# A change to a kernel

A Trainium2 kernel in raw Bass. Each change is traced through the code before it is run; then its result is given, and at the end why.

## The inputs

The reference program's inputs, by name, type and shape:

~~~text
x: float32 [2, 512, 144]
cond_1152: float32 [2, 144]
L0_cond_W_qkv: float32 [144, 432]
L0_cond_b_qkv: float32 [432]
L0_cond_W_proj: float32 [144, 144]
L0_cond_b_proj: float32 [144]
L0_cond_W_fc1: float32 [144, 576]
L0_cond_b_fc1: float32 [576]
L0_cond_W_fc2: float32 [576, 144]
L0_cond_b_fc2: float32 [144]
L0_cond_W_ada: float32 [144, 864]
L0_cond_b_ada: float32 [864]
L1_cond_qkv_w: float32 [144, 432]
L1_cond_qkv_b: float32 [432]
L1_cond_proj_w: float32 [144, 144]
L1_cond_proj_b: float32 [144]
L1_cond_fc1_w: float32 [144, 576]
L1_cond_fc1_b: float32 [576]
L1_cond_fc2_w: float32 [576, 144]
L1_cond_fc2_b: float32 [144]
L1_cond_ada_w: float32 [144, 864]
L1_cond_ada_b: float32 [864]
L2_cond_P: float32 [144, 64]
L2_cond_W: float32 [2016, 144]
L2_cond_b: float32 [2016]
L3_cond_w_adaln: float32 [144, 864]
L3_cond_b_adaln: float32 [864]
L3_cond_w_qkv: float32 [144, 432]
L3_cond_b_qkv: float32 [432]
L3_cond_w_proj: float32 [144, 144]
L3_cond_b_proj: float32 [144]
L3_cond_w_gate: float32 [144, 4]
L3_cond_w1: float32 [4, 144, 576]
L3_cond_b1: float32 [4, 576]
L3_cond_w2: float32 [4, 576, 144]
L3_cond_b2: float32 [4, 144]
~~~

## The kernel

This version passes the check below. Parts that the changes do not touch are left out, as marked.

~~~python
from contextlib import ExitStack
import concourse.bass as bass
from concourse import mybir
from concourse.alu_op_type import AluOpType as ALU
F32 = mybir.dt.float32
F32R = mybir.dt.float32r
ACT = mybir.ActivationFunctionType
AX = mybir.AxisListType
RED = bass.bass_isa.ReduceOp
B, L, C = 2, 512, 144
T = B * L // 128
H, D = 16, 9
FF = 4 * C
E = 4
NL = 3
TAIL = C - 128
ROT = 64
GR = 4
NG = H // GR
EPS = 1e-6
MC = [(0, 128), (128, 128), (256, 128), (384, 128), (512, 64)]
QC, KC, VC, PC, W1C = 0, 512, 1024, 1184, 1328
COLS = [W1C + FF, W1C + FF, W1C + E * FF + E]
GC = W1C + E * FF
NSQ = 16
TAYLOR = 12
# ... lines 27 to 29 left out
UNITS = 4 * B * NG
def unit_of(v):
# ... lines 32 to 40 stand in the diff
            return ctx.enter_context(nc.sbuf_tensor(name, shape, dt))
        def sem(name):
            return ctx.enter_context(nc.semaphore(name))
        psum = ctx.enter_context(nc.psum_tensor("psum", [128, 8, 512], F32))
# ... lines 45 to 50 left out
        tA = sb("tA", [128, B * L])
        tB = sb("tB", [96, B * L], F32R)
# ... lines 53 to 55 left out
        k_tmp = sb("k_tmp", [128, 512])
        q2 = sb("q2", [128, 2, 512], F32R)
# ... lines 58 to 64 stand in the diff
        oT = sb("oT", [128, 2, 512])
        tBf = oT[:].rearrange("p s q -> p (s q)")
        rden = sb("rden", [128, 16])
        G = sb("G", [128, B, 5, 512])
        Gf = G[:].rearrange("p b m q -> p (b m q)")
        adaA = [Gf[:, 2368 * s:2368 * s + 1184] for s in range(2)]
        adaB = [Gf[0:17, 2368 * s + 1184:2368 * s + 2368] for s in range(2)]
        skA, skB = ws[:, 0:4096], ws[0:17, 4096:8192]
        hq = Gf[:, 0:T * 3 * C].rearrange("p (t c) -> p t c", t=T)
        prod = [ws[:, k * H * H * D:(k + 1) * H * H * D] for k in range(3)]
        hden = ws[:, 6912:6912 + T * H].rearrange("p (t h) -> p t h", t=T)
        hmax = ws[:, 7040:7040 + 2 * H].rearrange("p (t h) -> p t h", t=2)
        tmp = sb("tmp", [128, 4, 2 * C])
        acc = tmp[:].rearrange("p n c -> p (n c)").rearrange("p (t c) -> p t c", c=C)
# ... lines 79 to 84 stand in the diff
        srepB = sb("srepB", [17, B, 128])
        mod = sb("mod", [128, NL, 4, 2, B])
        gates = sb("gates", [128, NL, B, 2 * C])
# ... lines 88 to 92 left out
        sgn = sb("sgn", [ROT, ROT])
        thr = sb("thr", [128, NSQ])
        eye2 = sb("eye2", [128, 2 * ROT])
        skew = sb("skew", [128, ROT])
        skp = sb("skp", [128, 2, ROT])
        n1 = sb("n1", [128, 2])
# ... lines 99 to 101 left out
        QA = sb("QA", [128, 2, C])
# ... lines 103 to 122 left out
        cw = sb("cw", [128, T, E])
        den = sb("den", [128, T])
        filled = [sem(f"bank{k}_filled") for k in range(8)]
# ... lines 126 to 135 stand in the diff
        wb_done = sem("wb_done")
        xe_nat = sem("xe_nat")
# ... lines 138 to 143 left out
        x_done = sem("x_done")
        x_final = sem("x_final")
        norm_max = sem("norm_max")
        rm_init = sem("rm_init")
        rm_less_one = sem("rm_less_one")
        rowsum = sem("rowsum")
# ... lines 150 to 159 left out
        hprod_done = sem("hprod_done")
        hs_done = sem("hs_done")
        hp_done = sem("hp_done")
        ho_done = sem("ho_done")
        head_norm = sem("head_norm")
# ... lines 165 to 167 left out
        pool_step = sem("pool_step")
# ... lines 169 to 172 left out
        def full(eng, job):
            k, n = use[job]
            eng.wait_ge(filled[k], n)
# ... lines 176 to 178 left out
        def evacuated(eng, job):
            k, n = use[job]
            eng.wait_ge(drained[k], n)
# ... lines 182 to 186 left out
        def _(pe):
            def claim(job, k):
                if uses[k]:
                    pe.wait_ge(drained[k], uses[k])
                uses[k] += 1
                use[job] = (k, uses[k])
                return psum[:, k, :]
            def tail_mm(o, lhsT, rhs, stop=True):
# ... lines 195 to 219 stand in the diff
                o = claim(("expm", k), EXPM_BANK)
                if k:
                    evacuated(pe, ("expm", k - 1))
                for b in range(B):
                    rows = slice(64 * b, 64 * b + 64)
                    for s in range(2):
                        left = skp[rows, s, :] if k < TAYLOR else Rm[rows, 1 - s, :]
                        last = pe.matmul(o[rows, s * ROT:(s + 1) * ROT], left, Rm[rows, s, :], start=True, stop=True)
                last.then_inc(filled[EXPM_BANK], 1)
            def reflect_row(i):
                if i:
                    pe.wait_ge(basis_updated, i)
                o = claim(("house", i), 7)
                pe.matmul(o[:, 0:C - i], ident[0:ROT, i:i + 1].broadcast_to([ROT, 128]), QA[0:ROT, 0, i:C],
                          start=True, stop=True).then_inc(filled[7], 1)
            def subspace_map():
                pe.wait_ge(basis_updated, ROT)
                o = claim("UT", 6)
                pe.transpose(o[0:ROT, 0:64], QA[64:128, 0, 0:ROT], ident[64:128, 64:128])
                pe.transpose(o[0:ROT, 64:C], QA[0:80, 1, 0:ROT], ident[0:80, 0:80]).then_inc(filled[6], 1)
# ... lines 240 to 242 left out
                for b in range(B):
                    rows = slice(64 * b, 64 * b + 64)
                    last = pe.matmul(o[rows, 0:C], Rm[rows, 1, :], UTx[rows, 0:C], start=True, stop=True)
                last.then_inc(filled[6], 1)
                evacuated(pe, "RU")
                for b in range(B):
                    o = claim(("MA", b), 6)
                    rows = slice(64 * b, 64 * b + 64)
                    pe.matmul(o[:, 0:C], UTx[rows, 0:128], RU[rows, :], start=True, stop=True)
# ... lines 252 to 262 stand in the diff
                    o = claim(("tA", s, half), 2 * half)
                    for j in range(4):
                        last = pe.transpose(o[:, j * 128:(j + 1) * 128], xe[:, 4 * half + j, 0:128], ident[:])
                    last.then_inc(filled[2 * half], 1)
                    o = claim(("tB", s, half), 2 * half + 1)
# ... lines 268 to 273 stand in the diff
            def token_major(name, s, wa, wb, width, banks):
                for pair in range(T // 2):
                    if pair % 2 == 0:
                        ready(s, pair // 2)
                    k = banks[pair % len(banks)]
                    o = claim((*name, pair), k)
                    for j in range(2):
                        tok = slice((2 * pair + j) * 128, (2 * pair + j + 1) * 128)
                        pe.matmul(o[:, j * width:(j + 1) * width], tA[:, tok], wa(pair // 2), start=True, stop=False)
                        last = tail_mm(o[:, j * width:(j + 1) * width], tB[:, tok], wb(pair // 2))
                    last.then_inc(filled[k], 1)
            def st_mm(n, i, kb, half):
# ... lines 286 to 288 left out
                for s in range(2):
                    last = pe.matmul(psum[:, 2 * half + s, :], km[:, i % 3, 2 * s + half, kb * 128:(kb + 1) * 128],
                                     q2[:, i % 2, :], start=True, stop=True)
                last.then_inc(filled[2 * half], 1)
# ... lines 293 to 304 left out
            def mx_mm(n, i, qt, j):
                for c in ((0, 2, 1, 3)[j],):
                    k = 4 + j % 2
                    o = claim(("mx", n, i, qt, c), k)
                    pe.matmul(o, q1[:, i % 2, qt * 128:(qt + 1) * 128], km[:, i % 3, c, :],
                              start=True, stop=True).then_inc(filled[k], 1)
                    for step in row_steps(n, (i * 4 + qt) * 4 + j):
                        reflect_row(step)
            def mt_mm(n, i):
                pe.wait_ge(mt_done, 2 * (n // 2 * 8 + i + 1))
                o = claim(("mt", n, i), 7)
                for qt in range(4):
                    last = pe.transpose(o[:, qt * 128:(qt + 1) * 128], mt[:, i % 2, qt * 128:(qt + 1) * 128], ident[:])
                last.then_inc(filled[7], 1)
            def ot_mm(n, i):
                evacuated(pe, ("pv", n, i))
                o = claim(("ot", n, i), 7)
                for qt in range(4):
                    last = pe.transpose(o[:, qt * 128:(qt + 1) * 128], oT[:, i % 2, qt * 128:(qt + 1) * 128], ident[:])
                last.then_inc(filled[7], 1)
            def hidden(n, e, b, s):
                ready(s, b)
                for m, (c0, w) in enumerate(MC):
# ... lines 328 to 335 stand in the diff
                for pair in range(2):
                    k = 4 + (2 * b + pair) % 4
                    o = claim(("f2", n, e, 2 * b + pair), k)
                    for j in range(2):
# ... lines 340 to 356 stand in the diff
                    evacuated(pe, ("v", n, pair))
                if n == 2:
                    pe.wait_ge(preset, 12)
                for u in range(UNITS + SCORES_AFTER + 2):
                    g, part = divmod(u, 4)
# ... lines 362 to 366 left out
                    for half in range(2):
# ... lines 368 to 378 left out
                        elif part in (1, 2) and g + 1 < B * NG:
                            qk_mm(n, s, g + 1, part == 1)
                        if maxima:
                            mx_mm(n, *maxima, 2 * half + 1)
# ... lines 383 to 390 stand in the diff
                        b, v = divmod(j, 4)
                        if v == 0:
# ... lines 393 to 417 stand in the diff
                for e in range(E if n == NL - 1 else 1):
                    for b in range(B):
# ... lines 420 to 423 left out
                if n == 1:
                    to_features(6)
                    subspace_map()
                    pe.wait_ge(m_done, 2)
# ... lines 428 to 457 stand in the diff
                             x[:, 2 * pair:2 * pair + 2, :]).then_inc(stored, 16)
            sp.wait_ge(stored, 16 * (T // 2))
        @block.vector
        def _(dve):
# ... lines 462 to 466 left out
            dve.memset(mt[:], 0.0).then_inc(preset, 1)
            dve.memset(xe[:], 0.0).then_inc(preset, 1)
            dve.wait_ge(preset, 2)
            for k in range(3):
                at = 128 + 32 * k + TAIL
                dve.memset(xe[:, :, at:at + 1], 1.0).then_inc(preset, 1)
            dve.memset(UTx[:], 0.0).then_inc(preset, 1)
            dve.memset(tiny[:], 1e-15)
            dve.memset(power[:, 0:T], -0.5).then_inc(preset, 1)
            dve.memset(power[:, T:T + 1], 0.5).then_inc(preset, 1)
            dve.wait_ge(preset, 8)
# ... lines 478 to 486 left out
            dve.tensor_copy(srepB[:], cB[:, 3, :].unsqueeze(2).broadcast_to([17, B, 128])).then_inc(silu_done, 1)
            def ada_vectors(n):
                v = full(dve, ("ada", n))[:, 0:16].rearrange("p (k a b) -> p k a b", k=4, a=2)
                for kind in range(4):
# ... lines 491 to 501 stand in the diff
                ins.then_inc(empty("skew"), 1)
                evacuated(dve, "skew")
                dve.tensor_reduce(n1[:, 0:1], skew[:], AX.X, ALU.add, apply_absolute_value=True).then_inc(rowsum, 1)
            def exponential_start():
                dve.wait_ge(norm_max, 1)
# ... lines 507 to 515 left out
                dve.tensor_copy(Rm_flat, eye2[:]).then_inc(rm_init, 1)
            def exponential(k):
                job = ("expm", k)
                if k >= TAYLOR:
# ... lines 520 to 522 left out
                    dve.tensor_scalar(Rk_flat, Rm_flat, sq[:, 1, sk:sk + 1], None, ALU.mult).then_inc(kept_done, 1)
# ... lines 524 to 533 left out
            def reflect_dots(i):
                dve.wait_ge(vrow_ready, i + 1)
                if i:
                    dve.wait_ge(basis_updated, i)
                for c in range(2):
                    ins = dve.tensor_tensor_reduce(out=junk[:, c, i:C], in0=QA[:, c, i:C], in1=vrow[:, i:C], scale=1.0,
                                                   scalar=0.0, op0=ALU.mult, op1=ALU.add, accum_out=dots[:, c:c + 1])
                ins.then_inc(dots_done, 1)
            def reflect_update(i):
                dve.wait_ge(reflector_done, i + 1)
                beta, den = qs[:, 3:4], qs[:, 4:5]
                dve.reciprocal(den, den)
                then(dve.scalar_tensor_tensor(ucol[:], QA[:, :, i], beta, dots[:], ALU.mult, ALU.subtract))
                then(dve.tensor_scalar(ucol[:], ucol[:], den, -1.0, ALU.mult, ALU.mult))
                for c in range(2):
                    ins = dve.scalar_tensor_tensor(QA[:, c, i:C], vrow[:, i:C], ucol[:, c:c + 1], QA[:, c, i:C], ALU.mult, ALU.add)
                ins.then_inc(basis_updated, 1)
            def subspace_map():
                o = full(dve, "UT")
                dve.tensor_copy(UTx[0:64, 0:C], o[0:ROT, 0:C])
                dve.tensor_copy(UTx[64:128, 0:C], o[0:ROT, 0:C]).then_inc(empty("UT"), 1)
# ... lines 555 to 560 left out
                for b in range(B):
                    job = ("MA", b)
                    o = full(dve, job)
                    dve.tensor_copy(MA[:, b, :], o[:, 0:C])
                    dve.tensor_copy(MB[:, b, :], o[0:96, C:2 * C])
# ... lines 566 to 577 stand in the diff
                    ins = dve.bn_stats(stats[:, tt, :], x[:, tt, :])
                then(ins)
                for tt in range(T):
                    ins = dve.bn_aggr(mv[:, tt, :], stats[:, tt, :])
                then(ins)
                dve.tensor_scalar(vare[:], mv[:, :, 1], EPS, None, ALU.add).then_inc(var_done, 1)
                norms[0] += 1
                dve.wait_ge(rstd_done, norms[0])
                for tt in range(T):
                    dve.tensor_scalar(xe[:, tt, 0:C], x[:, tt, :], mv[:, tt, 0:1], rstd[:, tt:tt + 1],
                                      ALU.subtract, ALU.mult).then_inc(xe_nat, 1)
            def mains(s, n, kind):
                for half in range(2):
                    job = ("tA", s, half)
                    o = full(dve, job)
                    dst, o = by_quarters(tA[:, half * L:(half + 1) * L], s), in_order(o, s)
                    if kind is None:
                        ins = dve.tensor_copy(dst, o)
                    else:
# ... lines 597 to 602 stand in the diff
                    job = (*name, pair)
                    o = full(dve, job)
                    if sent[0] >= 4:
                        dve.wait_ge(x_done, sent[0] - 3)
                    gt = gates[:, n, pair // 2, which * C:(which + 1) * C].unsqueeze(1).broadcast_to([128, 2, C])
                    dve.tensor_tensor(tmp[:, sent[0] % 4, :].rearrange("p (j c) -> p j c", j=2),
                                      o[:, 0:2 * C].rearrange("p (j c) -> p j c", j=2), gt, ALU.mult).then_inc(empty(job), 1)
                    sent[0] += 1
            def normalised(n, i):
# ... lines 612 to 616 left out
                dst = xe[:, 4 * b:4 * b + 4, g * GR * D:(g + 1) * GR * D].rearrange("p q (c d) -> p q c d", c=GR)
                rd = rden[:].rearrange("p (q c) -> p q c", q=4)
                for qt in range(4):
                    ins = dve.tensor_tensor(dst[:, qt], heads[:, qt, :, 0:D], rd[:, qt].unsqueeze(2).broadcast_to([128, GR, D]), ALU.mult)
# ... lines 621 to 655 left out
                normalised(n, B * NG - 1)
                dve.wait_ge(empty(("ot", n, B * NG - 1)), use[("ot", n, B * NG - 1)][1])
# ... lines 658 to 673 stand in the diff
                        dve.wait_ge(hp_done, t1 + 1)
                        dve.tensor_reduce(hden[:, t1], S, AX.X, ALU.add)
                        pv = prod[2].rearrange("p (h d k) -> p h d k", h=H, d=D)
                        vv = hq[:, t1, 2 * C:3 * C].rearrange("p (k d) -> p d k", k=H)
                        if t1:
# ... lines 679 to 688 stand in the diff
                    dst = xe[:, 4 * b:4 * b + 4, 0:C]
                    for u in range(4):
                        for hh in range(4):
                            fr, to = slice(32 * u, 32 * u + 32), slice(32 * hh, 32 * hh + 32)
                            src = hO[fr, 4 * b:4 * b + 4, :].rearrange("p v (g h d) -> p h g v d", h=4, d=D)[:, hh]
                            rd = hden[fr, 4 * b:4 * b + 4, :].rearrange("p v (g h) -> p h g v", h=4)[:, hh]
                            d = dst[to, :, 4 * u * D:4 * (u + 1) * D].rearrange("p g (v d) -> p g v d", v=4)
                            ins = dve.tensor_tensor(d, src, rd.unsqueeze(3).broadcast_to([32, 4, 4, D]), ALU.mult)
                    ins.then_inc(head_norm, 1)
                dve.wait_ge(head_norm, B)
                dve.memset(G[64:65, :, 4, :], 1.0).then_inc(preset, 1)
# ... lines 700 to 709 stand in the diff
                    attention(n)
                mains(s + 1, n, None)
                gated(("proj", n), n, 0)
# ... lines 713 to 724 stand in the diff
                    dve.tensor_copy(lg[:].rearrange("p t e -> p (t e)"), o[:, 0:T * E]).then_inc(empty("logits"), 1)
                    evacuated(dve, "logits")
# ... lines 727 to 735 left out
                    dve.tensor_tensor(cw[:], lg[:], m1[:].unsqueeze(2).broadcast_to([128, T, E]), ALU.subtract).then_inc(lg_ready, 1)
# ... lines 737 to 741 left out
                    for e in range(E):
                        for pair in range(T // 2):
                            job = ("f2", n, e, pair)
                            o = full(dve, job)
                            for j in range(2):
# ... lines 747 to 749 left out
                                else:
                                    ins = dve.scalar_tensor_tensor(acc[:, tt, :], o[:, j * C:(j + 1) * C], cw[:, tt, e:e + 1],
# ... lines 752 to 759 left out
                if n == 1:
# ... lines 761 to 764 left out
                    for pair in range(T // 2):
# ... lines 766 to 768 left out
                        ins = dve.tensor_tensor(xs, xs, o[:, 0:2 * C], ALU.add).then_inc(empty(job), 1)
                    evacuated(dve, job)
        @block.scalar
        def _(act):
# ... lines 773 to 775 left out
            def reflect_row(i):
                job = ("house", i)
                o = full(act, job)
                if i:
                    act.wait_ge(basis_updated, i)
                act.activation(vrow[:, i:C], o[:, 0:C - i], ACT.Copy).then_inc(vrow_ready, 1)
                act.activation(vsq[:, i:C], o[:, 0:C - i], ACT.Square, bias=tiny[:], accum_out=qs[:, 0:1]).then_inc(empty(job), 1)
            def tails(s, n, kind):
                for half in range(2):
                    job = ("tB", s, half)
                    o = full(act, job)
                    for dst, rows in ((tB, slice(0, 96)), (tBf, slice(32, 64))):
                        d, r = by_quarters(dst[rows, half * L:(half + 1) * L], s), in_order(o[rows, :], s)
                        if kind is None:
                            ins = act.activation(d, r, ACT.Copy)
                        else:
                            ins = act.activation(d, r, ACT.Identity, scale=mod[rows, n, kind + 1, 1, half:half + 1],
                                                 bias=mod[rows, n, kind, 1, half:half + 1])
                    ins.then_inc(empty(job), 1)
# ... lines 795 to 807 left out
            def attention(n):
# ... lines 809 to 816 left out
                for u in range(UNITS + SCORES_AFTER + 2):
                    g, part = divmod(u, 4)
                    scores = unit_of(u - SCORES_AFTER)
                    for pr in range(2):
                        if scores:
# ... lines 822 to 824 left out
                            act.activation(Pb[:, buf], psum[:, 2 * pr:2 * pr + 2, :], ACT.Exp,
                                           scale=float(D) ** -0.5).then_inc(empty(job), 1)
# ... lines 827 to 833 left out
                    if part in (1, 2) and g + 1 < B * NG:
                        high(n, g + 1, part == 1)
            def heads():
# ... lines 837 to 859 stand in the diff
                func = ACT.Gelu if n == 1 else ACT.Gelu_apprx_tanh
                for e in range(E if n == NL - 1 else 1):
                    for b in range(B):
                        for m, (c0, w) in enumerate(MC):
# ... lines 864 to 869 stand in the diff
        def _(pool):
            raised = {}
            def signal(ins, s):
                raised[s.name] = raised.get(s.name, 0) + 1
                ins.then_inc(s, 1)
                pool.wait_ge(s, raised[s.name])
            halves = [0]
            def tail_copies(half, job=None):
                if job == "heads":
                    pool.wait_ge(head_norm, half + 1)
                elif job:
                    evacuated(pool, job)
                else:
                    halves[0] += 1
                    pool.wait_ge(xe_nat, 4 * halves[0])
                rows = xe[:, 4 * half:4 * half + 4, :]
                for k in range(1, 3):
                    at = 128 + 32 * k
                    signal(pool.tensor_copy(rows[:, :, at:at + TAIL], rows[:, :, 128:C]), xe_dup)
            def tail_lows(s):
                for half in range(2):
                    evacuated(pool, ("tB", s, half))
                    cols = slice(half * L, (half + 1) * L)
                    signal(pool.tensor_tensor(tB[32:64, cols], tBf[32:64, cols], tB[32:64, cols].bitcast(F32),
                                       ALU.subtract), tB_done)
# ... lines 895 to 907 left out
            def rstds():
                norms[0] += 1
                pool.wait_ge(var_done, norms[0])
                signal(pool.tensor_tensor(rstd[:], vare[:], power[:, 0:T], ALU.pow), rstd_done)
# ... lines 912 to 918 left out
            def attention(n):
                masks(n, 0)
                for u in range(UNITS + 1):
                    g, part = divmod(u, 4)
# ... lines 923 to 926 left out
                    for m in range(4):
                        for step in row_steps(n, 4 * u + m, DOTS_AT):
                            reflector(step)
                    if u == 28:
# ... lines 931 to 948 stand in the diff
                pool.wait_ge(vrow_ready, i + 1)
# ... lines 950 to 952 left out
                evacuated(pool, ("house", i))
                signal(pool.tensor_tensor(root, sigma, power[:, T:T + 1], ALU.pow), pool_step)
                signal(pool.tensor_scalar(beta, sign2, 1.0, root, ALU.add, ALU.mult), pool_step)
# ... lines 956 to 971 stand in the diff
                    attention(n)
                tail_lows(s + 1)
                add_to_x(("proj", n))
                rstds()
# ... lines 976 to 984 stand in the diff
                    for half in range(2):
                        tail_copies(half)
                    tail_lows(6)
def constants():
# ... lines 989 to 1001 left out
    sgn = np.triu(np.ones((ROT, ROT), np.float32), 1) - np.tril(np.ones((ROT, ROT), np.float32), -1)
    eye2 = np.tile(np.eye(ROT, dtype=np.float32), (2, 2))
# ... lines 1004 to 1050 left out
    for n, ((wq, bq, wp, bp, wa, ba), (w1, b1, w2, b2)) in enumerate(zip(names, ffs)):
# ... lines 1052 to 1073 left out
    aug = np.zeros((256, C), np.float32)
# ... lines 1075 to 1088 left out
~~~

## The check

Each version is built for the chip and then run in the instruction-level simulator with its race detector on. The run must end, and the outputs must be finite and agree with the reference within bounds. A version can fail by a data race, a semaphore race, a deadlock, NaN or inf, wrong values, a read of memory that it has not written, or a refusal by the build. The simulator fills memory that was never written with NaN and refuses most reads of bytes that still belong to an earlier tile. The race detector takes semaphore waits and drains, with what follows from them, as order. Queue order serves between TensorE's matmuls and transposes, except in the row-tile case below; on another engine it does not order a compute instruction's write after an earlier compute instruction's read, whatever the distance. It also counts as data races, when nothing orders them, two engines on one PSUM bank and 32-partition quadrant, reads included; two matmuls from different row tiles of one tiling mode into one bank and quadrant; and two Pool instructions in which different Q7 cores both read or both write the same 16 partitions, the cores being counted from each operand's start partition. A wait on an engine's compute instruction covers its earlier compute instructions. Most reads of SBUF or PSUM bytes last written under another tensor's name are refused, padding included.

## Change 1, to the kernel above

~~~diff
--- before.py
+++ after.py
@@ -32,9 +32,14 @@
     return divmod(v, 4) if 0 <= v < UNITS else None
 ROW_PERIOD, ROW_AT, DOTS_AT, UPDATE_AT = 4, 2, 3, 5
 ROWS_IN_ATTENTION = (8 * 16 - UPDATE_AT - 1) // ROW_PERIOD + 1
+FIRST_ROWS = ROT - ROWS_IN_ATTENTION - 2 * T
+HEADS_ROW = ROT - 2 * T
 def row_steps(n, m, at=ROW_AT):
     step, off = divmod(m - at, ROW_PERIOD)
-    return [step] if n == 0 and off == 0 and 0 <= step < ROWS_IN_ATTENTION else []
+    return [FIRST_ROWS + step] if n == 0 and off == 0 and 0 <= step < ROWS_IN_ATTENTION else []
+def expm_steps(j):
+    each = -(-(TAYLOR + NSQ) // (T + 1))
+    return range(each * j, min(each * (j + 1), TAYLOR + NSQ))
 def build(nc, t, out):
     with ExitStack() as ctx:
         def sb(name, shape, dt=F32):
@@ -58,7 +63,6 @@
         ws = sb("ws", [128, 8192])
         Vh = ws[:, 0:4096].rearrange("p (t h d) -> p t h d", t=T, h=H)
         Pb = ws[:, 4096:8192].rearrange("p (n s q) -> p n s q", n=4, s=2)
-        raw = ws[:, 4096:8192]
         mt = sb("mt", [128, 2, 512])
         nmx = sb("nmx", [128, 2, 16])
         mhi = sb("mhi", [128, 2, 16], F32R)
@@ -79,6 +83,11 @@
         WA = sb("WA", [128, COLS[2]])
         WB = sb("WB", [96, COLS[2]], F32R)
         W2 = sb("W2", [128, E, 5, C])
+        WAs = [WA, sb("WA1", [128, COLS[1]]), WA]
+        WBs = [WB, sb("WB1", [96, COLS[1]], F32R), WB]
+        W2s = [W2, sb("W21", [128, 1, 5, C]), W2]
+        spare = W2[:, 1:E].rearrange("p e m c -> p (e m c)")
+        raws = [spare, spare, ws[:, 4096:8192]]
         cA = sb("cA", [128, 4, B])
         cB = sb("cB", [17, 4, B])
         srepA = sb("srepA", [128, B, 128])
@@ -126,10 +135,13 @@
         drained = [sem(f"bank{k}_drained") for k in range(8)]
         const_in = sem("const_in")
         ada_in = [sem(f"ada{n}_in") for n in range(NL)]
-        wa_in = sem("wa_in")
-        raw_in = sem("raw_in")
+        wa_in = [sem(f"weights{n}_in") for n in range(NL)]
+        raw_in = [sem(f"tail_weights{n}_in") for n in range(NL)]
+        wb_high = sem("wb_high")
         skew_in = sem("skew_in")
         x_in = sem("x_in")
+        sgn_in = sem("sgn_in")
+        basis_in = sem("basis_in")
         preset = sem("preset")
         silu_exp = sem("silu_exp")
         silu_done = sem("silu_done")
@@ -195,25 +207,29 @@
                 return pe.matmul(o, lhsT, rhs, start=False, stop=stop)
             def ada_vectors(n):
                 pe.wait_ge(ada_in[n], 32)
-                o = claim(("ada", n), 7)
+                o = claim(("ada", n), 6)
                 for kind in range(4):
                     for ab, (c0, m) in enumerate(((0, 128), (128, 96))):
                         at = (kind * 2 + ab) * B
                         c = kind * 224 + c0
                         pe.matmul(o[0:m, at:at + B], adaA[n % 2][:, c:c + m], cA[:, 3, :], start=True, stop=False)
                         last = tail_mm(o[0:m, at:at + B], adaB[n % 2][:, c:c + m], cB[:, 3, :])
-                last.then_inc(filled[7], 1)
+                last.then_inc(filled[6], 1)
+            def gate_vectors(n):
                 for b in range(B):
-                    o = claim(("gate", n, b), 7)
+                    o = claim(("gate", n, b), 6)
                     pe.matmul(o[:, 0:2 * C], srepA[:, b, :], adaA[n % 2][:, 896:1184], start=True, stop=False)
-                    tail_mm(o[:, 0:2 * C], srepB[:, b, :], adaB[n % 2][:, 896:1184]).then_inc(filled[7], 1)
-            def generators():
-                pe.wait_ge(skew_in, 32)
-                o = claim("skew", 3)
-                for j in range(ROT):
+                    tail_mm(o[:, 0:2 * C], srepB[:, b, :], adaB[n % 2][:, 896:1184]).then_inc(filled[6], 1)
+            def generators(part):
+                if part == 0:
+                    pe.wait_ge(skew_in, 32)
+                    claim("skew", 5)
+                o = psum[:, 5, :]
+                for j in range(ROT // 8 * part, ROT // 8 * (part + 1)):
                     pe.matmul(o[0:ROT, 2 * j:2 * j + 2], skA[:, j * ROT:(j + 1) * ROT], cA[:, 3, :], start=True, stop=False)
                     last = tail_mm(o[0:ROT, 2 * j:2 * j + 2], skB[:, j * ROT:(j + 1) * ROT], cB[:, 3, :])
-                last.then_inc(filled[3], 1)
+                if part == 7:
+                    last.then_inc(filled[5], 1)
             def exponential(k):
                 if k == 0:
                     pe.wait_ge(rm_init, 1)
@@ -252,11 +268,6 @@
                     pe.matmul(o[0:96, C:2 * C], UTx[rows, 128:224], RU[rows, :], start=True, stop=True).then_inc(filled[6], 1)
             pe.wait_ge(const_in, 16 * 7)
             pe.wait_ge(silu_done, 1)
-            ada_vectors(0)
-            generators()
-            ada_vectors(1)
-            ada_vectors(2)
-            pe.wait_ge(x_in, 64)
             def to_features(s):
                 for half in range(2):
                     pe.wait_ge(xe_dup, 2 * (2 * s + half + 1))
@@ -268,6 +279,24 @@
                     for j in range(4):
                         last = pe.transpose(o[0:96, j * 128:(j + 1) * 128], xe[:, 4 * half + j, 128:224], ident[:])
                     last.then_inc(filled[2 * half + 1], 1)
+            for i in range(FIRST_ROWS):
+                if i == 0:
+                    pe.wait_ge(basis_in, 16)
+                    pe.wait_ge(const_in, 16 * 7)
+                reflect_row(i)
+                if i == 0:
+                    pe.wait_ge(silu_done, 1)
+                    ada_vectors(0)
+                if i == 1:
+                    gate_vectors(0)
+                if i == 3:
+                    to_features(0)
+                if 4 <= i < 12:
+                    generators(i - 4)
+                if i in (12, 14):
+                    ada_vectors(i // 2 - 5)
+                if i in (13, 15):
+                    gate_vectors(i // 2 - 5)
             def ready(s, half):
                 evacuated(pe, ("tA", s, half))
                 pe.wait_ge(tB_done, 2 * s + half + 1)
@@ -328,8 +357,8 @@
                     k = m % 4
                     o = claim(("f1", n, e, b, m), k)
                     c = W1C + e * FF + c0
-                    pe.matmul(o[0:w, :], WA[:, c:c + w], tA[:, b * L:(b + 1) * L], start=True, stop=False)
-                    tail_mm(o[0:w, :], WB[:, c:c + w], tB[:, b * L:(b + 1) * L]).then_inc(filled[k], 1)
+                    pe.matmul(o[0:w, :], WAs[n][:, c:c + w], tA[:, b * L:(b + 1) * L], start=True, stop=False)
+                    tail_mm(o[0:w, :], WBs[n][:, c:c + w], tB[:, b * L:(b + 1) * L]).then_inc(filled[k], 1)
             def back(n, e, b):
                 for m in range(1, 5):
                     evacuated(pe, ("f1", n, e, b, m))
@@ -340,17 +369,17 @@
                         tok = slice((2 * pair + j) * 128, (2 * pair + j + 1) * 128)
                         for m, (c0, w) in enumerate(MC):
                             w += m == 4
-                            last = pe.matmul(o[:, j * C:(j + 1) * C], G[0:w, b, m, tok], W2[0:w, e, m, :],
+                            last = pe.matmul(o[:, j * C:(j + 1) * C], G[0:w, b, m, tok], W2s[n][0:w, e, m, :],
                                              start=(m == 0), stop=(m == 4))
                     last.then_inc(filled[k], 1)
             def qk_mm(n, s, i, part):
                 b, g = divmod(i, NG)
                 o = claim(("qk", n, i, part), 7)
                 c = (QC, KC)[part] + g * 128
-                pe.matmul(o, WA[:, c:c + 128], tA[:, b * L:(b + 1) * L], start=True, stop=False)
-                tail_mm(o, WB[:, c:c + 128], tB[:, b * L:(b + 1) * L]).then_inc(filled[7], 1)
+                pe.matmul(o, WAs[n][:, c:c + 128], tA[:, b * L:(b + 1) * L], start=True, stop=False)
+                tail_mm(o, WBs[n][:, c:c + 128], tB[:, b * L:(b + 1) * L]).then_inc(filled[7], 1)
             def attention_mm(n, s):
-                token_major(("v", n), s, lambda b: WA[:, VC:VC + 160], lambda b: WB[:, VC:VC + 160], 160, [4, 5, 6, 7])
+                token_major(("v", n), s, lambda b, n=n: WAs[n][:, VC:VC + 160], lambda b, n=n: WBs[n][:, VC:VC + 160], 160, [4, 5, 6, 7])
                 qk_mm(n, s, 0, 1)
                 qk_mm(n, s, 0, 0)
                 for pair in range(T // 2):
@@ -383,8 +412,9 @@
                 ot_mm(n, B * NG - 1)
             for n in range(NL):
                 s = [0, 3, 7][n]
-                to_features(s)
-                pe.wait_ge(wa_in, 32 * (n + 1))
+                if n:
+                    to_features(s)
+                pe.wait_ge(wa_in[n], 32)
                 pe.wait_ge(wb_done, n + 1)
                 if n == 1:
                     for j in range(T):
@@ -393,25 +423,27 @@
                             ready(s, b)
                         o = claim(("hqkv", j), j)
                         tok = slice(j * 128, (j + 1) * 128)
-                        pe.matmul(o[:, 0:3 * C], tA[:, tok], WA[:, 0:3 * C], start=True, stop=False)
-                        tail_mm(o[:, 0:3 * C], tB[:, tok], WB[:, 0:3 * C]).then_inc(filled[j], 1)
-                    for k in range(TAYLOR + NSQ):
-                        exponential(k)
+                        pe.matmul(o[:, 0:3 * C], tA[:, tok], WAs[n][:, 0:3 * C], start=True, stop=False)
+                        tail_mm(o[:, 0:3 * C], tB[:, tok], WBs[n][:, 0:3 * C]).then_inc(filled[j], 1)
+                    reflect_row(HEADS_ROW)
+                    for j in range(T + 1):
+                        for i in (HEADS_ROW + 2 * j + 1, HEADS_ROW + 2 * j + 2):
+                            if i < ROT:
+                                reflect_row(i)
+                        for k in expm_steps(j):
+                            exponential(k)
                 else:
                     attention_mm(n, s)
                 to_features(s + 1)
-                token_major(("proj", n), s + 1, lambda b: WA[:, PC:PC + C], lambda b: WB[:, PC:PC + C], C, [4, 5, 6, 7])
+                token_major(("proj", n), s + 1, lambda b, n=n: WAs[n][:, PC:PC + C], lambda b, n=n: WBs[n][:, PC:PC + C], C, [4, 5, 6, 7])
                 to_features(s + 2)
-                if n == 0:
-                    for i in range(ROWS_IN_ATTENTION, ROT):
-                        reflect_row(i)
                 if n == NL - 1:
                     o = claim("logits", 7)
                     for tt in range(T):
                         ready(s + 2, tt // 4)
                         tok = slice(tt * 128, (tt + 1) * 128)
-                        pe.matmul(o[:, tt * E:(tt + 1) * E], tA[:, tok], WA[:, GC:GC + E], start=True, stop=False)
-                        last = tail_mm(o[:, tt * E:(tt + 1) * E], tB[:, tok], WB[:, GC:GC + E])
+                        pe.matmul(o[:, tt * E:(tt + 1) * E], tA[:, tok], WAs[n][:, GC:GC + E], start=True, stop=False)
+                        last = tail_mm(o[:, tt * E:(tt + 1) * E], tB[:, tok], WBs[n][:, GC:GC + E])
                     last.then_inc(filled[7], 1)
                 if n == 1:
                     pe.wait_ge(preset, 11)
@@ -428,30 +460,40 @@
                     token_major(("rot",), 6, lambda b: MA[:, b, :], lambda b: MB[:, b, :], C, [4, 5, 6, 7])
         @block.sync
         def _(sp):
+            sp.dma_start(QA[:], t["aug"]).then_inc(basis_in, 16)
             for name, dst in (("ident", ident[:]), ("neg_lo", neg_lo[:]), ("silu_fix", silu_fix[:]), ("tri", tri[:]),
                               ("condA", cA[:, 0, :]), ("condB", cB[:, 0, :]), ("thr", thr[:])):
                 sp.dma_start(dst, t[name]).then_inc(const_in, 16)
-            for n in range(NL):
-                if n == 2:
-                    for b in range(B):
-                        evacuated(sp, ("gate", 0, b))
+            def vectors(n):
                 sp.dma_start(adaA[n % 2], ada_h[n][0:128, :]).then_inc(ada_in[n], 16)
                 sp.dma_start(adaB[n % 2], ada_h[n][128:145, :]).then_inc(ada_in[n], 16)
-                if n == 0:
-                    sp.dma_start(skA, t["skew_w"][0:128, :]).then_inc(skew_in, 16)
-                    sp.dma_start(skB, t["skew_w"][128:145, :]).then_inc(skew_in, 16)
-                    for name, dst in (("sgn", sgn[:]), ("aug", QA[:]), ("eye2", eye2[:]),
-                                      ("x", x[:])):
-                        src = t[name].rearrange("(t p) c -> p t c", p=128) if name == "x" else t[name]
-                        sp.dma_start(dst, src).then_inc(x_in, 16)
-            evacuated(sp, "skew")
-            for n in range(NL):
-                if n:
-                    sp.wait_ge(x_done, 8 * n)
-                sp.dma_start(raw[0:96, 0:COLS[n]], t[f"wb{n}"]).then_inc(raw_in, 16)
-                sp.dma_start(WA[:, 0:COLS[n]], t[f"wa{n}"]).then_inc(wa_in, 16)
+            def weights(n):
+                sp.dma_start(WAs[n][:, 0:COLS[n]], t[f"wa{n}"]).then_inc(wa_in[n], 16)
                 ne = E if n == NL - 1 else 1
-                sp.dma_start(W2[:, 0:ne, :, :], t[f"w2{n}"]).then_inc(wa_in, 16)
+                if n == NL - 1:
+                    sp.wait_ge(wb_done, 2)
+                sp.dma_start(W2s[n][:, 0:ne, :, :], t[f"w2{n}"]).then_inc(wa_in[n], 16)
+            def tail_weights(n):
+                sp.dma_start(raws[n][0:96, 0:COLS[n]], t[f"wb{n}"]).then_inc(raw_in[n], 16)
+            vectors(0)
+            sp.dma_start(x[:], t["x"].rearrange("(t p) c -> p t c", p=128)).then_inc(x_in, 16)
+            sp.dma_start(skA, t["skew_w"][0:128, :]).then_inc(skew_in, 16)
+            sp.dma_start(skB, t["skew_w"][128:145, :]).then_inc(skew_in, 16)
+            for name, dst in (("sgn", sgn[:]), ("eye2", eye2[:])):
+                sp.dma_start(dst, t[name]).then_inc(sgn_in, 16)
+            tail_weights(0)
+            weights(0)
+            vectors(1)
+            for b in range(B):
+                evacuated(sp, ("gate", 0, b))
+            vectors(2)
+            sp.wait_ge(wb_done, 1)
+            tail_weights(1)
+            weights(1)
+            sp.wait_ge(x_done, 8)
+            weights(2)
+            sp.wait_ge(head_norm, B)
+            tail_weights(2)
             for pair in range(T // 2):
                 sp.wait_ge(x_final, pair + 1)
                 sp.dma_start(out.rearrange("(t p) c -> p t c", p=128)[:, 2 * pair:2 * pair + 2, :],
@@ -491,11 +533,12 @@
                     dve.tensor_scalar(mod[:, n, kind, 0, :], v[:, kind, 0, :], float(kind % 2), None, ALU.add)
                     ins = dve.tensor_scalar(mod[0:96, n, kind, 1, :], v[0:96, kind, 1, :], float(kind % 2), None, ALU.add)
                 ins.then_inc(empty(("ada", n)), 1)
+            def gate_vectors(n):
                 for b in range(B):
                     o = full(dve, ("gate", n, b))
                     dve.tensor_copy(gates[:, n, b, :], o[:, 0:2 * C]).then_inc(empty(("gate", n, b)), 1)
             def generators():
-                dve.wait_ge(x_in, 64)
+                dve.wait_ge(sgn_in, 32)
                 o = full(dve, "skew")
                 for b in range(B):
                     ins = dve.tensor_tensor(skew[64 * b:64 * b + 64, :], o[0:ROT, b:2 * ROT:2], sgn[:], ALU.mult)
@@ -566,12 +609,6 @@
                     dve.tensor_copy(MBf[:, b, :], o[0:96, C:2 * C]).then_inc(empty(job), 1)
                     evacuated(dve, job)
                     dve.tensor_tensor(MB[64:96, b, :], MBf[64:96, b, :], MB[64:96, b, :].bitcast(F32), ALU.subtract).then_inc(m_done, 1)
-            ada_vectors(0)
-            generators()
-            ada_vectors(1)
-            ada_vectors(2)
-            dve.memset(ws[:, 0:4096], 0.0).then_inc(preset, 1)
-            dve.memset(G[64:65, :, 4, :], 1.0).then_inc(preset, 1)
             norms = [0]
             def layernorm(s):
                 for tt in range(T):
@@ -597,6 +634,34 @@
                         ins = dve.tensor_scalar(dst, o, mod[:, n, kind + 1, 0, half:half + 1],
                                                 mod[:, n, kind, 0, half:half + 1], ALU.mult, ALU.add)
                     ins.then_inc(empty(job), 1)
+            def low_tail_weights(n):
+                dve.wait_ge(raw_in[n], 16)
+                dve.wait_ge(wb_high, n + 1)
+                dve.tensor_tensor(WBs[n][64:96, 0:COLS[n]], raws[n][64:96, 0:COLS[n]],
+                                  WBs[n][64:96, 0:COLS[n]].bitcast(F32), ALU.subtract).then_inc(wb_done, 1)
+            for i in range(FIRST_ROWS):
+                if i == 0:
+                    dve.wait_ge(basis_in, 16)
+                reflect_dots(i)
+                if i == 1:
+                    ada_vectors(0)
+                    gate_vectors(0)
+                if i == 2:
+                    dve.wait_ge(x_in, 16)
+                    layernorm(0)
+                if i == 4:
+                    mains(0, 0, 0)
+                if i == 6:
+                    low_tail_weights(0)
+                if i == 12:
+                    generators()
+                if i in (13, 15):
+                    ada_vectors((i - 11) // 2)
+                    gate_vectors((i - 11) // 2)
+                if i == 14:
+                    dve.memset(ws[:, 0:4096], 0.0).then_inc(preset, 1)
+                reflect_update(i)
+            dve.memset(G[64:65, :, 4, :], 1.0).then_inc(preset, 1)
             sent = [0]
             def gated(name, n, which):
                 for pair in range(T // 2):
@@ -658,16 +723,20 @@
             def heads():
                 exponential_start()
                 for j in range(T + 1):
-                    for k in range(3 * j, min(3 * j + 3, TAYLOR + NSQ)):
-                        exponential(k)
+                    first, second = HEADS_ROW + 2 * j, HEADS_ROW + 2 * j + 1
+                    if j < T:
+                        reflect_dots(first)
                     if j < T:
                         S = hS[:, j % 4]
-                        dve.wait_ge(hprod_done, j + 1)
+                        dve.wait_ge(hprod_done, 2 * (j + 1))
                         if j >= 4:
                             dve.wait_ge(ho_done, j - 3)
                         then(dve.tensor_reduce(S, prod[j % 2].rearrange("p (h k d) -> p h k d", h=H, k=H), AX.X, ALU.add))
                         then(dve.tensor_reduce(hmax[:, j % 2], S, AX.X, ALU.max))
                         dve.tensor_tensor(S, S, hmax[:, j % 2].unsqueeze(2).broadcast_to([128, H, H]), ALU.subtract).then_inc(hs_done, 1)
+                        reflect_update(first)
+                    if j == 0:
+                        reflect_dots(second)
                     if j >= 1:
                         t1 = j - 1
                         S = hS[:, t1 % 4]
@@ -679,10 +748,14 @@
                             dve.wait_ge(ho_done, t1)
                         then(dve.tensor_tensor(pv, S.unsqueeze(2).broadcast_to([128, H, D, H]),
                                                vv.unsqueeze(1).broadcast_to([128, H, D, H]), ALU.mult))
+                        if j < T:
+                            reflect_dots(second)
                         dve.reciprocal(hden[:, t1], hden[:, t1])
                         dve.tensor_reduce(hO[:, t1, :].rearrange("p (h d) -> p h d", h=H), pv, AX.X, ALU.add).then_inc(ho_done, 1)
-                for k in range(3 * T + 3, TAYLOR + NSQ):
-                    exponential(k)
+                    if j < T:
+                        reflect_update(second)
+                    for k in expm_steps(j):
+                        exponential(k)
                 exponential_end()
                 dve.wait_ge(ho_done, T)
                 for b in range(B):
@@ -700,10 +773,9 @@
                 dve.memset(ws[:, 0:4096], 0.0).then_inc(preset, 1)
             for n in range(NL):
                 s = [0, 3, 7][n]
-                if n == 1:
-                    dve.wait_ge(x_done, 8)
-                layernorm(s)
-                mains(s, n, 0)
+                if n:
+                    layernorm(s)
+                    mains(s, n, 0)
                 if n == 1:
                     heads()
                 else:
@@ -713,12 +785,9 @@
                 dve.wait_ge(x_done, sent[0])
                 layernorm(s + 2)
                 mains(s + 2, n, 2)
-                if n == 0:
-                    for i in range(ROWS_IN_ATTENTION, ROT):
-                        reflect_dots(i)
-                        reflect_update(i)
                 if n < NL - 1:
                     gated(("f2", n, 0), n, 1)
+                    low_tail_weights(n + 1)
                     dve.wait_ge(x_done, sent[0])
                 else:
                     o = full(dve, "logits")
@@ -837,23 +906,36 @@
                 for j in range(T):
                     job = ("hqkv", j)
                     act.activation(hq[:, j, :], full(act, job)[:, 0:3 * C], ACT.Copy).then_inc(empty(job), 1)
+                reflect_row(HEADS_ROW)
                 for j in range(T):
                     act.wait_ge(hs_done, j + 1)
                     act.activation(hS[:, j % 4], hS[:, j % 4], ACT.Exp, scale=float(D) ** -0.5).then_inc(hp_done, 1)
+                    for i in (HEADS_ROW + 2 * j + 1, HEADS_ROW + 2 * j + 2):
+                        if i < ROT:
+                            reflect_row(i)
+            def high_tail_weights(n):
+                act.wait_ge(raw_in[n], 16)
+                act.activation(WBs[n][:, 0:COLS[n]], raws[n][0:96, 0:COLS[n]], ACT.Copy).then_inc(wb_high, 1)
+            act.wait_ge(preset, 8)
+            for i in range(FIRST_ROWS):
+                reflect_row(i)
+                if i == 3:
+                    evacuated(act, ("ada", 0))
+                    tails(0, 0, 0)
+                if i == 5:
+                    high_tail_weights(0)
             act.wait_ge(preset, 10)
             for n in range(NL):
                 s = [0, 3, 7][n]
-                evacuated(act, ("ada", n))
-                tails(s, n, 0)
+                if n:
+                    evacuated(act, ("ada", n))
+                    tails(s, n, 0)
                 if n == 1:
                     heads()
                 else:
                     attention(n)
                 tails(s + 1, n, None)
                 tails(s + 2, n, 2)
-                if n == 0:
-                    for i in range(ROWS_IN_ATTENTION, ROT):
-                        reflect_row(i)
                 if n == NL - 1:
                     act.wait_ge(lg_ready, 1)
                     act.activation(cnt[:, 1], cw[:], ACT.Exp).then_inc(lg_exp, 1)
@@ -864,6 +946,8 @@
                             job = ("f1", n, e, b, m)
                             o = full(act, job)
                             act.activation(G[0:w, b, m, :], o[0:w, :], func).then_inc(empty(job), 1)
+                if n < NL - 1:
+                    high_tail_weights(n + 1)
                 if n == 1:
                     tails(6, n, None)
         @block.gpsimd
@@ -931,18 +1015,28 @@
                         tail_copies(0, ("ot", n, 3))
                 tail_copies(1, ("ot", n, 7))
             def heads():
+                def products(j, half):
+                    if half == 0:
+                        evacuated(pool, ("hqkv", j))
+                        if j >= 2:
+                            pool.wait_ge(hs_done, j - 1)
+                    hh = slice(half * H // 2, (half + 1) * H // 2)
+                    q, k = (hq[:, j, p * C:(p + 1) * C].rearrange("p (h d) -> p h d", h=H) for p in range(2))
+                    pj = prod[j % 2].rearrange("p (h k d) -> p h k d", h=H, k=H)[:, hh]
+                    signal(pool.tensor_tensor(pj, q[:, hh].unsqueeze(2).broadcast_to([128, H // 2, H, D]),
+                                              k.unsqueeze(1).broadcast_to([128, H // 2, H, D]), ALU.mult), hprod_done)
+                for j in range(2):
+                    products(j, 0)
+                    products(j, 1)
                 for j in range(T):
-                    evacuated(pool, ("hqkv", j))
-                    if j >= 2:
-                        pool.wait_ge(hs_done, j - 1)
-                    q, k = (hq[:, j, p * C:(p + 1) * C].rearrange("p (h d) -> p h d", h=H) for p in range(2))
-                    pj = prod[j % 2].rearrange("p (h k d) -> p h k d", h=H, k=H)
-                    signal(pool.tensor_tensor(pj, q.unsqueeze(2).broadcast_to([128, H, H, D]),
-                                              k.unsqueeze(1).broadcast_to([128, H, H, D]), ALU.mult), hprod_done)
+                    reflector(HEADS_ROW + 2 * j)
+                    if j + 2 < T:
+                        products(j + 2, 0)
+                    reflector(HEADS_ROW + 2 * j + 1)
+                    if j + 2 < T:
+                        products(j + 2, 1)
                 for half in range(2):
                     tail_copies(half, "heads")
-            pool.wait_ge(rowsum, 1)
-            signal(pool.partition_all_reduce(n1[:, 1:2], n1[:, 0:1], 128, RED.max), norm_max)
             def reflector(i):
                 sigma, root, sign2, beta, den = (qs[:, c:c + 1] for c in range(5))
                 alpha = vrow[:, i:i + 1]
@@ -956,16 +1050,24 @@
                 signal(pool.tensor_scalar(den, alpha, beta, sigma, ALU.mult, ALU.subtract), pool_step)
                 pool.wait_ge(dots_done, i + 1)
                 signal(pool.tensor_scalar(alpha, alpha, beta, None, ALU.subtract), reflector_done)
+            for i in range(FIRST_ROWS):
+                reflector(i)
+                if i == 2:
+                    rstds()
+                    for half in range(2):
+                        tail_copies(half)
+                if i == 4:
+                    tail_lows(0)
+                if i == 12:
+                    pool.wait_ge(rowsum, 1)
+                    signal(pool.partition_all_reduce(n1[:, 1:2], n1[:, 0:1], 128, RED.max), norm_max)
             for n in range(NL):
                 s = [0, 3, 7][n]
-                pool.wait_ge(raw_in, 16 * (n + 1))
-                signal(pool.tensor_copy(WB[:, 0:COLS[n]], raw[0:96, 0:COLS[n]]), pool_step)
-                signal(pool.tensor_tensor(WB[64:96, 0:COLS[n]], raw[64:96, 0:COLS[n]], WB[64:96, 0:COLS[n]].bitcast(F32),
-                                   ALU.subtract), wb_done)
-                rstds()
-                for half in range(2):
-                    tail_copies(half)
-                tail_lows(s)
+                if n:
+                    rstds()
+                    for half in range(2):
+                        tail_copies(half)
+                    tail_lows(s)
                 if n == 1:
                     heads()
                 else:
@@ -976,9 +1078,6 @@
                 for half in range(2):
                     tail_copies(half)
                 tail_lows(s + 2)
-                if n == 0:
-                    for i in range(ROWS_IN_ATTENTION, ROT):
-                        reflector(i)
                 if n < NL - 1:
                     add_to_x(("f2", n, 0))
                 if n == 1:
~~~

### Trace

1. Hunks in order.
 - Constants: T=8, ROWS_IN_ATTENTION=(128-5-1)//4+1=31, FIRST_ROWS=64-31-16=17, HEADS_ROW=48; `row_steps` is offset by 17; `expm_steps` is new.
 - Buffers: WA1, WB1, W21 added; `raws` in W2[:,1:E] for n=0,1 and in ws[:,4096:] for n=2.
 - Semaphores: wa_in and raw_in per layer; wb_high, sgn_in, basis_in new.
 - PE: ada and gate to bank 6, skew to bank 5 in eight parts; a 17-row prologue; weights by layer; rows 48-63 and the exponential interleaved in heads.
 - SP: new load order. DVE: prologue, `low_tail_weights`, heads order. ACT: `high_tail_weights`, rows. Pool: split products, reflectors.

2. Coverage of rows. Prologue 0..16; attention n=0 gives 17+step for step 0..30, so 17..47 (last update at m=5+120=125, inside 128); heads 48..63. PE heads: row 48 first, then j=0: 49,50; j=3: 55,56; j=7: 63 (64 is cut); j=8: none. ACT has the same sequence. DVE takes 48+2j and 49+2j for j<8, Pool the same. `basis_updated` reaches 64 for `subspace_map`.

3. Exponential split: each=ceil(28/9)=4. j=0 gives 0..3, j=3 gives 12..15, j=6 gives 24..27, j=7 and j=8 are empty. PE and DVE both call the same function.

4. Can the prologue lock? PE i=0: row 0, then ada(0) in bank 6. DVE i=1 issues dots(1), then drains ada(0). PE i=1: row 1 waits basis 1, which update(0) gives; gate(0,0) waits drained[6]≥1, gate(0,1) waits ≥2; DVE supplies both at i=1. DVE i=2: dots(2) precedes layernorm(0), so Pool reflector(2) finishes with dots_done 3, then `rstds()` answers var_done. Pool makes xe_dup 4; PE i=3 transposes. ACT i=3 takes tails after row 3; PE row 4 follows to_features(0). DVE i=4 dots(4) needs ACT row 4, which comes after those tails; nothing there waits for DVE mains. Pool i=4 `tail_lows(0)` needs only ACT.

5. Later prologue trips. DVE i=6 waits wb_high 1, raised by ACT at i=5. PE parts 0..7 run at i=4..11, and filled[5] is raised at i=11; DVE `generators()` runs at i=12. Pool i=12 does reflector(12) (dots_done 13 came before generators) and then waits rowsum. PE ada(12//2-5=1) at 12, gate(1) at 13, ada(2) at 14, gate(2) at 15; DVE (13-11)//2=1 and (15-11)//2=2. At 13, PE row 13 is issued before gate(1,0), so dots(13) can run and DVE then drains ada(1). Closed by `if i in (13, 15)` on both sides.

6. Does bank 5 hold skew undisturbed from i=4 to 11? to_features(0) uses banks 0..3, house 7, ada 6. No other claim of 5 falls there. Each start/tail pair closes before the next starts in that bank, so the cleared bits hurt no open group.

7. Startup values. Row 0 reads ident and QA: PE waits const_in 112 and basis_in 16; DVE waits basis_in. ACT reads tiny after preset 8: xe ones bring it to 5, UTx 6, power 7 and 8, and tiny precedes power. Pool reads power behind vrow_ready, whose producer ACT waited preset 8. DVE covers x by x_in 16, sgn and eye2 by sgn_in 32.

8. Is `mod` read on DVE at i=4 without a wait on its write at i=1? PE gate(0,0) waited drained[6]≥1 before to_features(0), and `full(dve, ("tA",...))` carries that. ACT has `evacuated(act, ("ada", 0))`.

9. ada memory in G. vectors(2) overwrites slot 0 after gate(0,b) is evacuated; PE's earlier ada reads are in queue order before gate. The ones memset covers partition 64, columns 2048..2559 and 4608..5119; adaA[1] is columns 2368..3551, an overlap. The memset follows the DVE loop, where gate(1) was consumed at i=13, so PE's reads are over. adaB[0] stops at partition 16.

10. ws. The zero memset at i=14 follows `full(dve,"skew")`. Preset becomes 9, then 10 after the ones; heads gives 11 and 12, as PE's waits expect. ACT writes Pb only after attention matmuls that PE issues after the skew reads.

11. Raw weights. spare has 3·720=2160 columns, COLS[0]=COLS[1]=1904; raws[2] has 4096 against 3636. tail_weights(0) writes beside W2[:,0:1]. tail_weights(1) waits wb_done 1; the low subtraction waited wb_high, so both readers are done. weights(2): x_done 8 means the n=0 f2 matmuls ended, freeing WA and W2[:,0]; `sp.wait_ge(wb_done, 2)` frees spare. tail_weights(2) waits head_norm 2: prod up to 6912, hden and hmax reads are over by then. ACT's n=2 Pb writes come after PE's wb_done 3, so after the DVE read of raws[2].

12. WB reuse: ACT writes WB for n=2 after the n=1 gelus, whose fills follow all n=0 PE reads. ACT and DVE write rows 0:96 then 64:96, the second ordered by wb_high. `WBs[n][64:96]`, raw and output all start at partition 64, a legal same-quadrant pair. The F32R result comes from an engine write, as before.

13. Can `low_tail_weights(2)` block? DVE has issued all four f2 drains first; ACT needs only PE f1 fills, and raw_in[2] needs wb_done 2 and head_norm, both earlier. The same holds for n=1 at the end of n=0.

14. Heads, first trip. Pool does products 0 and 1 (hprod_done 4), reflector(48), then products(2,0), which waits hs_done 1. DVE: dots(48), hprod_done 2, hs_done 1, update(48), dots(49), update(49), exponential 0..3. PE: rows 49 and 50 wait basis 49 and 50, then expm. ACT: hs_done 1, exp, rows 49, 50.

15. Middle trip j=3: DVE dots(54) needs ACT row 54 from its j=2 trip, done after basis 54. hprod_done 8 needs products(3,1), which Pool issues at its j=1 after reflector(51), finished in DVE j=1. DVE waits hp_done 3, from ACT j=2. dots(55) needs PE row 55, issued after expm 8..11, which DVE answered in its j=2. Last: j=7 wants hprod_done 16, from Pool j=5; dots(63), update(63); j=8 uses hp_done 8.

16. Data in heads. Products(j) overwrites prod[j%2] after hs_done j-1, which covers the reduce of j-2. Slices 0:8 and 8:16 give [128,8,16,9] on all three operands. dots(second) stands after the completed pv write and before hden's reciprocal; `then` closes both dependencies. dots writes wait basis_updated i, so the prior ucol read is over. The allocation of junk and vsq is left out, as are hS and hO.

17. Bank 7 rows against hqkv(7): claim waits its ACT drain. EXPM_BANK is not printed, but every claim waits for drained, and even bank 7 would be free once ACT finishes row 50 on basis 50.

18. Removed waits. `dve.wait_ge(x_done, 8)` at n=1 was redundant beside `dve.wait_ge(x_done, sent[0])` with sent=8 after f2. PE's x_in wait served QA; basis_in serves now. SP's skew wait protected raw in ws, which no longer lands there before heads.

19. Space grows by 7616+7616+2880=18112 bytes per partition. Many allocations are left out, so the total cannot be formed; this stays the main open risk.

20. Weighing: no order, count or shape failed. The riskiest new access is the raw tail weights inside W2[:,1:E], closed by `sp.wait_ge(wb_done, 2)` ahead of the W2 load; next is the row interleave in heads, whose waits all point backwards. The forecast is that it passes, with SBUF space and unseen aliases as the remaining doubts.

Verdict before the run: it passes the check (chance of passing: 80 in 100).

### Result

The version passed the check.

## Why change 1 passed

A near version deadlocked:

~~~text
DeadlockException: Deadlock detected!
simulate(): machine quiescent with 13 timeline(s) still parked — deadlock:
  Core 0: ACT waits for PE, PE waits for ACT.
  Core 0: ACT is stuck at I-5602 (EventSemaphore, just before kernel.py:851): bank7_filled (Sem107) is 2 and must be >= 3. PE I-86 (Matmult, kernel.py:249) would add 1, but comes 3 instructions after I-82, where PE is stuck; 139 more instructions would add to it.
  Core 0: PE is stuck at I-82 (Matmult, kernel.py:221): bank6_drained (Sem114) is 1 and must be >= 2. ACT I-5676 (Activation, kernel.py:882) would add 1, but comes 54 instructions after I-5602, where ACT is stuck; 40 more instructions would add to it.
[cut]
~~~

From that version to this one:

~~~diff
--- before.py
+++ after.py
@@ -646,6 +646,6 @@
                 if i == 1:
                     ada_vectors(0)
+                    gate_vectors(0)
                 if i == 2:
-                    gate_vectors(0)
                     dve.wait_ge(x_in, 16)
                     layernorm(0)
@@ -658,6 +658,5 @@
                 if i in (13, 15):
                     ada_vectors((i - 11) // 2)
-                if i in (14, 16):
-                    gate_vectors((i - 12) // 2)
+                    gate_vectors((i - 11) // 2)
                 if i == 14:
                     dve.memset(ws[:, 0:4096], 0.0).then_inc(preset, 1)
~~~

The place most easily broken is the bank 6 hand-over in the prologue. At `i == 1` PE issues `reflect_row(1)` and then `gate_vectors(0)`, which claims bank 6 twice. The first claim needs `drained[6]` at 1, from ada(0). The second needs 2, from DVE's copy of gate(0,0). PE issues row 2 only after that second claim.

DVE must therefore drain gate(0,0) before it waits for row 2. Here `gate_vectors(0)` stands under `if i == 1:`, after `reflect_dots(1)` and before `reflect_dots(2)`.

The near version drained it at `i == 2`, behind `reflect_dots(2)`, whose `dve.wait_ge(vrow_ready, i + 1)` needs 3. The message fits: `bank6_drained` is 1 and must be 2, while ACT waits for `bank7_filled` 3 with rows 0 and 1 delivered. PE I-86, three instructions past I-82, is likely row 2.

DVE's part of the message is cut, so its place in the cycle comes from the code. The message offers ACT I-5676 as a source of the increment, but by the code the second drain of bank 6 is DVE's. Moving the later gates from 14 and 16 to `if i in (13, 15)` removes the same cycle at rows 14 and 16 (not run).

The rule comes from the code's `claim` and in-order waits: a bank must be drained before its consumer waits on work queued behind the next claim.

On a chip. No chip run of this version is shown, and a pass in the simulator leaves that open.

The trace in hindsight. The forecast was right. Step 4 decided it: it placed the drains that both gate claims wait for at DVE `i=1` and counted `drained[6]` at 1 and 2. Step 5 did the same for trips 12 to 15. Step 17's "every claim waits for drained" is false: `claim` waits only `if uses[k]`, so a bank's first claim waits for nothing. Step 17 also rested on the unprinted EXPM_BANK, and step 16 noted that the allocations of junk, vsq, hS and hO are not printed. The pass settles the SBUF space doubt of step 19 (18112 bytes added per partition) and the unseen aliases, as far as the simulator checks them. Step 20 ranked the raw weights in W2 as riskiest; the near version broke at the gate drains that step 4 had closed.

To carry over. When PSUM hand-overs are interleaved with a row-by-row chain across engines, check for each repeated claim of a bank that the consumer's drain comes before its wait on any row the producer queues behind that claim.
